# A change to a kernel

A Trainium2 kernel in raw Bass. Each change is traced through the code before it is run; then its result is given, and at the end why.

## The inputs

The reference program's inputs, by name, type and shape:

~~~text
x: float32 [12500, 64]
src: int32 [212500]
dst: int32 [212500]
edge_attr_32: float32 [212500, 32]
L0_gnn_W: float32 [64, 64]
L0_gnn_att_src: float32 [4, 16]
L0_gnn_att_dst: float32 [4, 16]
L0_gnn_bias: float32 [64]
L0_gnn_gamma: float32 [64]
L0_gnn_beta: float32 [64]
L1_gnn_Ws: float32 [3, 64, 64]
L1_gnn_bs: float32 [3, 64]
L1_gnn_W_out: float32 [64, 64]
L1_gnn_b_out: float32 [64]
L2_gnn_W1: float32 [5, 64, 128]
L2_gnn_b1: float32 [5, 128]
L2_gnn_W2: float32 [5, 128, 64]
L2_gnn_b2: float32 [5, 64]
L2_gnn_We1: float32 [5, 32, 64]
L2_gnn_be1: float32 [5, 64]
L2_gnn_We2: float32 [5, 64, 64]
L2_gnn_be2: float32 [5, 64]
L2_gnn_res_w: float32 [5]
L2_gnn_dot_scale: float32 [5]
L2_gnn_ln_g: float32 [5, 64]
L2_gnn_ln_b: float32 [5, 64]
L3_gnn_W: float32 [64, 64]
L3_gnn_gamma: float32 [64]
L3_gnn_beta: float32 [64]
~~~

## The kernel

This version passes the check below. Parts that the changes do not touch are left out, as marked.

~~~python
import concourse.bass as bass
from concourse import mybir
from collections import namedtuple
from contextlib import ExitStack
F32 = mybir.dt.float32
BF16 = mybir.dt.bfloat16
I32 = mybir.dt.int32
F8 = mybir.dt.float8e4
ALU = mybir.AluOpType
ACT = mybir.ActivationFunctionType
AX = mybir.AxisListType
P = 128
G = 8
# ... lines 14 to 68 left out
        self.semaphore, self.count = semaphore, 0
# ... lines 70 to 72 left out
def build(nc, L, src_idx, dst_tiles, dst_groups, x_in, attr, l0_params, l1_params, l2_params,
# ... lines 74 to 82 left out
    with ctx:
# ... lines 84 to 259 left out
        s_turn = sem("s_turn")
        s_idx = [sem(f"s_idx{u}") for u in range(U)]
        s_rows = [sem(f"s_rows{u}") for u in range(U)]
# ... lines 263 to 403 left out
        before = small[:, at:at + P]
# ... lines 405 to 582 left out
        def index_loads(sp, indices, after_rows=None, beside=None):
            for u in range(U):
                sp.dma_start(idx_buf[:, u, :], of_group(indices, u)).then_inc(s_idx[u], 16)
            def body(g, i, u, ahead):
                if beside:
                    beside(g, i, u)
                sp.wait_ge(s_rows[u], (i + 1) * (16 * G))
# ... lines 590 to 594 left out
        def gather(pool, source, slot_rows, wait_free):
            with pool.Fori(0, ITER) as i:
                for u in range(U):
                    pool.wait_ge(s_idx[u], (i + 1) * 16)
                    wait_free(pool, i * U + u, i, u)
                    pool.sem_inc(s_turn, 1)
                    for t in range(G):
# ... lines 602 to 604 left out
                        ).then_inc(s_rows[u], 16)
# ... lines 606 to 615 left out
        def make_onehot(dve, g, to, iota_bank, op=ALU.is_equal):
# ... lines 617 to 686 left out
        def strip_pass(block):
            @block.sync
            def _(sp):
# ... lines 690 to 697 left out
                def strip(s, i, h):
                    for k in range(CHUNKS):
                        sp.wait_ge(s_chunk_used, s * CHUNKS + (k + 1))
                        sp.sem_inc(s_turn, 1)
                        sp.dma_start(hot_words[:, k, :], strip_slice(s + 1, k)).then_inc(s_chunk[k], 16)
                with sp.Fori(0, (NS - 3) // 2) as i:
                    for h in range(2):
                        for n in range(2):
                            u = 2 * h + n
                            sp.wait_ge(s_rows[u], (i + 1) * (16 * G))
                            sp.sem_inc(s_turn, 1)
# ... lines 709 to 713 left out
            def _(pool):
                with pool.Fori(0, FARG // U) as i:
                    for u in range(U):
                        pool.wait_ge(s_idx[u], (i + 1) * 16)
                        pool.wait_ge(s_sum, i * U + (u + 1))
                        pool.sem_inc(s_turn, 1)
                        for t in range(G):
# ... lines 721 to 723 left out
                            ).then_inc(s_rows[u], 16)
# ... lines 725 to 734 left out
            def _(pe):
                N = CHUNKS * OPS
                pe.sem_inc(s_sum, U)
                def expand(s, n):
                    k, q = divmod(n, OPS)
                    if q == 0:
                        pe.wait_ge(s_chunk[k], (s + 1) * 16)
                        pe.sem_inc(s_turn, 1)
# ... lines 743 to 747 left out
                def aggregate(s, n, h):
# ... lines 749 to 752 left out
                    pe.sem_inc(s_turn, 1)
# ... lines 754 to 762 left out
                def far_group(g, i, u):
                    pe.wait_ge(s_rows[u], (i + 1) * (16 * G))
# ... lines 765 to 863 left out
        for counts, by in ((op_of, OPS_A_TURN), (filled_of, FILLED_A_TURN), (own_of, ADDS_A_TURN), (adds_of, ADDS_A_TURN)):
# ... lines 865 to 868 left out
        def work(i, pos, tail=False):
            if pos >= (TAIL if tail else TURN + TURN):
                return None
            if not tail:
                i, pos = i + pos // TURN, pos % TURN
            h, k, f = (REST if tail else CYCLE)[pos]
            m = pos + (TURN * (HS // 2) if tail else 0)
            turns = 0 if tail else i
            def count(counts, by):
                return turns * by + counts[m] if m in counts else None
            common = dict(n=i * TURN + pos, begins=isinstance(i, int) and i * TURN + pos == 0, side=pos % 2, op=count(op_of, OPS_A_TURN),
                          ring=op_of[m] % 2, own=count(own_of, ADDS_A_TURN), adds=count(adds_of, ADDS_A_TURN), added=added_of.get(m, 0),
                          follows_near=is_near(m - 1))
            if f is None:
                c = h * CHUNKS + k
                return Work(near=True, s=i * 2 + h, k=k, g=None, u=None, round=None, tiles=CELLS, slot=c % 2, attr=c % 2,
                            loads=i * CHUNKS + (c // 2 + 1), filled=count(filled_of, FILLED_A_TURN), **common)
            per = 2 * (CHUNKS - 1)
            return Work(near=False, s=None, k=None, g=i * per + f, u=f % U, round=i * (per // U) + (f // U + 1), tiles=G, slot=f % 2,
                        attr=2 + f % 2, loads=i * (per // 2) + (f // 2 + 1), filled=None, **common)
        def pair_of_banks(n):
            return banks[:, n % 2 * 2:n % 2 * 2 + 2, :].rearrange("p b e -> p (b e)")
        def hybrid_pass(block):
            w1, b1 = COLS["l2"](params, "We1"), COLS["l2"](params, "be1")
            w2 = COLS["l2"](params, "We2")
            @block.sync
            def _(sp):
                first = sp.value_load(slice_i[0:1, 0:1], min_val=0, max_val=NG - HF)
                sp.sem_inc(s_slice, 1)
                def indices(g, u):
                    sp.dma_start(idx_buf[:, u, :], of_group(src_idx, first + g)).then_inc(s_idx[u], 16)
                def far_attributes(g, slot):
                    sp.dma_start(attr_buf[:, 2 + slot, :, :].rearrange("p a e -> p (a e)"), of_group(attr, first + g)).then_inc(s_attr[2 + slot], 16)
                def cell_attributes(s, k, slot):
                    sp.dma_start(attr_buf[:, slot, :, :].rearrange("p a e -> p (a e)"),
                                 cell_attr[bass.ds(s, 1), :, k * 2 * P:(k + 1) * 2 * P].rearrange("o p e -> (o p) e")).then_inc(s_attr[slot], 16)
                def hot_chunk(s, k):
                    sp.dma_start(hot_words[:, k, :], strip_slice(s, k)).then_inc(s_chunk[k], 16)
                cell_attributes(0, 0, 0)
                far_attributes(0, 0)
                hot_chunk(0, 0)
                cell_attributes(0, 1, 1)
                far_attributes(1, 1)
                for u in range(U):
                    indices(u, u)
                for k in range(1, CHUNKS):
                    hot_chunk(0, k)
                def next_attributes(w):
                    sp.wait_ge(s_hid, w.n + 1)
                    sp.sem_inc(s_turn, 1)
                    if w.near:
                        k = w.k + 2
                        cell_attributes(w.s + k // CHUNKS, k % CHUNKS, w.slot)
                    else:
                        far_attributes(w.g + 2, w.slot)
                def turn(w, w_ahead, last):
                    if w_ahead and not (last and (w_ahead.k + 2 >= CHUNKS if w_ahead.near else w_ahead.g + 2 >= HF)):
                        next_attributes(w_ahead)
                    if last:
                        return
                    if w.near:
                        sp.wait_ge(s_added, w.n + (1 + AHEAD))
                        sp.sem_inc(s_turn, 1)
                        hot_chunk(w.s + 1, w.k)
                    else:
                        sp.wait_ge(s_rows[w.u], w.round * (16 * G))
                        sp.sem_inc(s_turn, 1)
                        indices(w.g + U, w.u)
                for pos in range(3):
                    next_attributes(work(0, pos))
                with sp.Fori(0, HS // 2) as i:
                    for pos in range(TURN):
                        turn(work(i, pos), work(i, pos + 3), False)
                for pos in range(TAIL):
                    turn(work(HS // 2, pos, True), work(HS // 2, pos + 3, True), True)
            @block.gpsimd
            def _(pool):
                with pool.Fori(0, HF // U) as i:
                    for u in range(U):
                        pool.wait_ge(s_idx[u], (i + 1) * 16)
                        pool.wait_ge(s_msg, i * U + (u + 1))
                        pool.sem_inc(s_turn, 1)
                        for t in range(G):
                            pool.indirect_dma_start(
                                out=edge_rows[:, u, t, :], out_offset=None, in_=table,
                                in_offset=bass.IndirectOffsetOnAxis(ap=idx_buf[:, u, t:t + 1], axis=0),
                            ).then_inc(s_rows[u], 16)
            @block.scalar
            def _(act):
                act.sem_inc(s_edge, 2)
                def copy_hidden(w):
                    act.wait_ge(s_hid, w.n + 1)
                    act.wait_ge(s_edge, w.n + 1)
                    act.activation(hidden[:, w.side, :], bank[4], ACT.Identity, bias=b1).then_inc(s_act_hid, 1)
                def high_part(w):
                    act.wait_ge(s_mult, w.n + 1)
                    act.wait_ge(s_added, w.n + (AHEAD - 1))
                    act.activation(sent[:, w.side, 0:w.tiles, 0:D], products[:, w.side, 0:w.tiles, :], ACT.Copy).then_inc(s_high, 1)
                def middle_part(w):
                    act.wait_ge(s_left, w.n + 1)
                    act.activation(sent[:, w.side, 0:w.tiles, D:2 * D], products[:, w.side, 0:w.tiles, :], ACT.Copy).then_inc(s_middle, 1)
                def turn(w_next, w_ahead):
                    if w_next:
                        high_part(w_next)
                    if w_ahead:
                        copy_hidden(w_ahead)
                    if w_next:
                        middle_part(w_next)
                copy_hidden(work(0, 0))
                copy_hidden(work(0, 1))
                turn(work(0, 0), work(0, 2))
                with act.Fori(0, HS // 2) as i:
                    for pos in range(TURN):
                        turn(work(i, pos + 1), work(i, pos + 3))
                for pos in range(TAIL):
                    turn(work(HS // 2, pos + 1, True), work(HS // 2, pos + 3, True))
            @block.tensor
            def _(pe):
                def hidden_layer(w):
                    pe.wait_ge(s_attr[w.attr], w.loads * 16)
                    if not w.begins:
                        pe.wait_ge(s_act_hid, w.n)
                    for pair in range(2):
                        ins = pe.matmul(bank[4][:, pair * 2 * P:(pair + 1) * 2 * P], w1[:, pair * P:(pair + 1) * P],
                                        attr_buf[:, w.attr, :, :].rearrange("p a e -> p (a e)"), start=True, stop=True)
                    ins.then_inc(s_hid, 1)
                def edge_features(w):
                    pe.wait_ge(s_leaky, w.n + 1)
                    if not w.begins:
                        pe.wait_ge(s_mult, w.n)
                    pe.matmul(bank[5], ones_bf, bias_parts.unsqueeze(1).broadcast_to([P, G, D]), start=True, stop=False)
                    for half in range(2):
                        for pair in range(2):
                            t, at = 4 * half + 2 * pair, (2 * pair + half) * P
                            ins = pe.matmul(bank[5][:, t * D:(t + 2) * D], hidden[:, w.side, at:at + P], w2,
                                            start=False, stop=(half == 1 and pair == 1))
                    ins.then_inc(s_edge, 1)
                def expand(w):
                    pe.wait_ge(s_chunk[w.k], w.s * 16 + 16)
                    pe.sem_inc(s_turn, 1)
                    for part, cells in enumerate((range(0, 4), range(4, CELLS))):
                        pe.wait_ge(s_free, w.op + (part + 1))
                        pe.sem_inc(s_turn, 1)
                        to = pair_of_banks(w.ring + part)
                        for j in cells:
                            for side in range(2):
                                ins = pe.matmul(to[:, j % 4 * 2 * P:j % 4 * 2 * P + 3 * D], hot_buf[:, w.k, j, side * P:(side + 1) * P],
                                                table_parts[:, 2 * (w.k * CELLS + j) + side, :], start=(side == 0), stop=(side == 1))
                        ins.then_inc(s_fill, 1)
                def add_up(w):
                    pe.wait_ge(s_message, w.n + 3)
                    if w.near:
                        if w.k == 0:
                            pe.wait_ge(s_strip, w.s + 1)
                        pe.sem_inc(s_turn, 1)
                        for j in range(CELLS):
                            for half in range(2):
                                ins = pe.matmul(bank[6][:, half * 3 * D:(half + 1) * 3 * D],
                                                hot_buf[:, w.k, j, (2 + half) * P:(3 + half) * P], sent[:, w.side, j, :],
                                                start=(w.k == 0 and j == 0 and half == 0), stop=(w.k == CHUNKS - 1 and j == CELLS - 1),
                                                skip_group_check=True)
                    else:
                        pe.wait_ge(s_hot, w.g + 1)
                        pe.wait_ge(s_free, w.op + 1)
                        for t in range(G):
                            ins = pe.matmul(pair_of_banks(w.ring)[:, 0:3 * D], group_hot[:, w.slot, t, :], sent[:, w.side, t, :],
                                            start=(t == 0), stop=(t == G - 1))
                    ins.then_inc(s_added, 1)
                def turn(w, w_later, w_ahead):
                    if w_ahead:
# ... lines 1039 to 1055 left out
            def _(dve):
# ... lines 1057 to 1080 left out
                def multiply(w):
# ... lines 1082 to 1087 left out
                    else:
                        dve.wait_ge(s_rows[w.u], w.round * (16 * G))
# ... lines 1090 to 1183 left out
        def max_pass(block):
# ... lines 1185 to 1203 left out
            def _(dve):
# ... lines 1205 to 1208 left out
                def split(g, i, u, n):
# ... lines 1210 to 1212 left out
                    if n == 0:
                        dve.wait_ge(s_rows[u], (i + 1) * (16 * G))
# ... lines 1215 to 1299 left out
        def attention_pass(block):
# ... lines 1301 to 1325 left out
            def _(pool):
                def record(n, slot):
                    pool.wait_ge(s_tr_sb, n + 2)
                    pool.wait_ge(s_split, n * 2 + 2)
                    pool.sem_inc(s_turn, 1)
                    for t in range(G):
                        pool.indirect_dma_start(
                            out=records, out_offset=bass.IndirectOffsetOnAxis(ap=idx_buf[:, slot, t:t + 1], axis=0),
                            in_=record_buf[slot][:, t, :], in_offset=None).then_inc(s_rows[slot], 16)
# ... lines 1335 to 1339 left out
                for slot in range(3):
                    pool.wait_ge(s_rows[slot], (THIRDS + (slot > 0)) * 16 * G)
            @block.scalar
            def _(act):
# ... lines 1344 to 1363 left out
                def record(n, slot, used):
                    act.wait_ge(s_tr, n + 4)
                    if used is not None:
                        act.wait_ge(s_rows[slot], used * (16 * G))
# ... lines 1368 to 1371 left out
            def _(dve):
# ... lines 1373 to 1436 left out
                def record(n, slot, used):
                    if used is not None:
                        dve.wait_ge(s_rows[slot], used * (16 * G))
# ... lines 1440 to 1488 left out
        def bring_chunks(block, x, summed=False, clear=False):
            @block.gpsimd
            def _(pool):
                def body(i):
                    if summed:
                        pool.wait_ge(s_ln_sum, i * 2 + 2)
                    for slot in range(2):
                        c = i * 2 + slot
                        pool.wait_ge(s_chunk_t, c + 1)
                        pool.sem_inc(s_turn, 1)
# ... lines 1499 to 1552 left out
        def layer_norm(dve, then, n, x, to, gamma=None, beta=None, signal=None, before=0):
# ... lines 1554 to 1572 left out
        def layer_norm_root(act, n, before=0):
# ... lines 1574 to 1627 left out
        def store_spans(sp, to, source, takes=1):
# ... lines 1629 to 1719 left out
        with nc.Block() as block:
# ... lines 1721 to 1723 left out
            def _(sp):
# ... lines 1725 to 1729 left out
                def strip(s, i, u, more):
                    for k in range(CHUNKS):
                        sp.wait_ge(s_hot_t_sb, s * (2 * CHUNKS) + (2 * k + 4))
                        sp.sem_inc(s_turn, 1)
                        sp.wait_ge(s_dst, s * CHUNKS + (k + 1))
                        sp.sem_inc(s_turn, 1)
# ... lines 1736 to 1738 left out
                        sp.sem_inc(s_turn, 1)
                        sp.dma_start(cell_attr[bass.ds(s, 1), :, k * 2 * P:(k + 1) * 2 * P].rearrange("o p e -> (o p) e"),
                                     attr_buf[:, (u + k) % 2, :, :].rearrange("p a e -> p (a e)")).then_inc(s_spill[(u + k) % 2], 16)
                    if more:
                        sp.wait_ge(s_chunk_x, s * CHUNKS + CHUNKS)
                        sp.sem_inc(s_turn, 1)
# ... lines 1745 to 1757 left out
            def _(pool):
                pool.iota(numbers_256, pattern=[[1, 2 * P]], base=0, channel_multiplier=0,
                          allow_small_or_imprecise_dtypes=True).then_inc(s_pool, 1)
                def strip(s, i, u, last):
                    pool.wait_ge(s_attr[u], (i + 1) * 16)
                    for k in range(CHUNKS):
                        pool.wait_ge(s_tr, s * CHUNKS + (k + 1))
                        pool.sem_inc(s_turn, 1)
# ... lines 1766 to 1769 left out
            def _(dve):
# ... lines 1771 to 1774 left out
                def strip(s, i, u, last):
                    dve.wait_ge(s_attr[u], (i + 1) * 16)
                    for k in range(CHUNKS):
# ... lines 1778 to 1782 left out
                        dve.sem_inc(s_turn, 1)
# ... lines 1784 to 1819 left out
            def _(act):
# ... lines 1821 to 1826 left out
                def strip(s, i, u, last):
                    for k in range(CHUNKS):
                        for part, tiles in enumerate((slice(0, 4), slice(4, 7))):
# ... lines 1830 to 1832 left out
                            act.sem_inc(s_turn, 1)
# ... lines 1834 to 2015 left out
        def between_layers(block, layer):
# ... lines 2017 to 2079 left out
            def _(pool):
                def gamma(j):
                    pool.wait_ge(s_ln_var, j * 4 + 4)
                    pool.sem_inc(s_turn, 1)
                    pool.tensor_tensor(span_of(tmp, j), span_of(tmp, j), over_blocks(ln_g[:, :], D, S), ALU.mult).then_inc(s_scaled, 1)
                def beta(j):
# ... lines 2086 to 2088 left out
                    pool.sem_inc(s_turn, 1)
# ... lines 2090 to 2222 left out
        with nc.Block() as block:
# ... lines 2224 to 2234 left out
            def _(dve):
# ... lines 2236 to 2252 left out
                layer_norm(dve, then, 1, whole(acc), x_outer[:, :, :], signal=s_turn, before=1)
            @block.sync
            def _(sp):
                stores = 0
                for k, q in enumerate(PIECES):
                    sp.wait_ge(s_turn, k + 1)
# ... lines 2259 to 2332 left out
~~~

## The check

Each version is built for the chip and then run in the instruction-level simulator with its race detector on. The run must end, and the outputs must be finite and agree with the reference within bounds. A version can fail by a data race, a semaphore race, a deadlock, NaN or inf, wrong values, a read of memory that it has not written, or a refusal by the build. The simulator fills memory that was never written with NaN and refuses most reads of bytes that still belong to an earlier tile.

## Change 1, to the kernel above

~~~diff
--- before.py
+++ after.py
@@ -953,6 +953,8 @@
                                 out=edge_rows[:, u, t, :], out_offset=None, in_=table,
                                 in_offset=bass.IndirectOffsetOnAxis(ap=idx_buf[:, u, t:t + 1], axis=0),
                             ).then_inc(s_rows[u], 16)
+                        pool.wait_ge(s_rows[u], (i + 1) * (16 * G))
+                        pool.sem_inc(s_turn, 1)
             @block.scalar
             def _(act):
                 act.sem_inc(s_edge, 2)
~~~

### Trace

1. The diff has one hunk, in `hybrid_pass`, in the gpsimd body. After the `for t in range(G)` loop of gathers, still inside `for u in range(U)`, it adds `pool.wait_ge(s_rows[u], (i + 1) * (16 * G))` and `pool.sem_inc(s_turn, 1)`. It touches the semaphores `s_rows[u]` and `s_turn`. No buffer, bank, shape or index changes.

2. Placement. If the wait sat inside the `t` loop, the first gather would leave `s_rows[u]` at 16 while 128 is asked, and Pool would stop. The added lines are indented to the level of `for t in range(G):`, so they run after all eight gathers have been issued.

3. Threshold by hand, with G = 8 and so 16 * G = 128. On trip i = 0 for any u, eight DMAs each carry `.then_inc(s_rows[u], 16)`, which makes 128, and the wait asks 128. On trip i = 5, six rounds give 768 and the wait asks 6 * 128 = 768. On the last trip, i = HF // U - 1, the total is (HF // U) * 128 and the wait asks exactly that. Every threshold can be reached.

4. Does `s_rows[u]` start the pass at zero? Other users in this pass are `sp.wait_ge(s_rows[w.u], w.round * (16 * G))` and `dve.wait_ge(s_rows[w.u], w.round * (16 * G))`. The round is `i * (per // U) + (f // U + 1)`, so the first is 1 and asks 128. They count from the same base as the new line, which closes the point.

5. Can different increments meet the wait? The Trainium skill's DMA page warns that DMAs in flight on one semaphore can mix their partial counts. Here the eight gathers of one group share `s_rows[u]`, but the value asked is the full sum of everything issued on it so far. The round i + 1 gathers for the same u come after the wait on the same Pool program, so the value cannot pass (i + 1) * 128 before the wait is met. No partial count can stand in for another.

6. Deadlock: does completion of those gathers need anything that Pool has yet to do? The gathers read `table` and `idx_buf[:, u, t:t + 1]` and write `edge_rows[:, u, t, :]`. Their gates, `s_idx[u]` at (i + 1) * 16 and `s_msg` at i * U + (u + 1), were already met before issue. The skill's DMA page says that DMA engines do not wait on semaphores, so issued gathers finish by themselves. Pool is merely held until they land.

7. Does holding Pool starve another engine into a cycle? SP reloads an index slot after `s_rows[w.u]` reaches `w.round * (16 * G)`, the value whose arrival also releases Pool. DVE's `multiply` waits for the same value. Neither needs group g + 1 before group g is complete. Pool then reaches group g + 1 with its old gates on `s_idx` and `s_msg`, unchanged. Gathers for different u no longer overlap, which costs time and adds no edge back into a finished group.

8. Memory. No access has moved ahead of a wait. `edge_rows[:, u]` is still overwritten only after the `s_msg` gate, and `idx_buf[:, u]` is still rewritten by SP only after `s_rows[u]`. The additional order can only remove overlaps.

9. `s_turn`. The new line adds HF increments per run of this pass if U divides HF. Does a wait count on it? The printed hybrid code has only `sem_inc(s_turn, 1)`, by SP, Pool and PE, with no wait. The one printed wait is `sp.wait_ge(s_turn, k + 1)` in the last block, whose first value is 1. With the many earlier increments, that wait has meaning only if the semaphore starts again from zero; the lines that reset it are left out. Pool already increments it once per group here, so a reset at the end of this pass would have to follow Pool's program. The new increment lies within that program as well, and its last one comes after the last gather.

10. Legality. Pool waiting on DMA completions appears in `attention_pass` as `pool.wait_ge(s_rows[slot], ...)`, and `(i + 1) * (16 * G)` is a loop-register expression of the form `sp.wait_ge(s_rows[u], (i + 1) * (16 * G))` already uses. The `sem_inc` also separates this wait from the next trip's `pool.wait_ge(s_idx[u], ...)`.

11. Weighing: the riskiest addition is Pool's wait on its own gathers. It is closed by eight `.then_inc(s_rows[u], 16)` issued before it, equal to its threshold on each trip. The unseen reset of `s_turn` leaves a small doubt. The forecast is a pass, with less overlap between gathers.

Verdict before the run: it passes the check (chance of passing: 95 in 100).

### Result

The version passed the check. It also gave the right result on a Trainium2 chip.

## Why change 1 passed

A near version failed with a semaphore race:

~~~text
SemaphoreRace: Pool (I-13321) waits for semaphore $129 s_rows0 >= 16, which can be met by Pool (I-13312) (incremented it to 16) and also by Pool (I-13315) (incremented it to 32): on hardware the wait may pass after either.
~~~

From that version to this one:

~~~diff
--- before.py
+++ after.py
@@ -950,11 +950,10 @@
                         pool.sem_inc(s_turn, 1)
                         for t in range(G):
-                            if t >= 2:
-                                pool.wait_ge(s_rows[u], i * (16 * G) + (t - 1) * 16)
-                                pool.sem_inc(s_turn, 1)
                             pool.indirect_dma_start(
                                 out=edge_rows[:, u, t, :], out_offset=None, in_=table,
                                 in_offset=bass.IndirectOffsetOnAxis(ap=idx_buf[:, u, t:t + 1], axis=0),
                             ).then_inc(s_rows[u], 16)
+                        pool.wait_ge(s_rows[u], (i + 1) * (16 * G))
+                        pool.sem_inc(s_turn, 1)
             @block.scalar
             def _(act):
~~~

The version holds because the added wait asks for the complete sum. Each group issues eight gathers, each with `.then_inc(s_rows[u], 16)`, so with G = 8 round i ends at `(i + 1) * (16 * G)`: 128 on the first. The wait stands after the `t` loop, and the next increments on the same `s_rows[u]` are issued by Pool only after it. Every increment issued so far is therefore needed, and no other set can meet it.

The easiest break was a wait for part of that sum. The near version had one: `if t >= 2:` with `pool.wait_ge(s_rows[u], i * (16 * G) + (t - 1) * 16)`. At i = 0, t = 2 it asks 16 while two gathers, t = 0 and t = 1, are in flight on `s_rows0`. The message says that 16 or more can be met by Pool (I-13312) or by Pool (I-13315), likely those two gathers. The rule comes from the message and from the Trainium skill's DMA page: DMAs sharing a semaphore finish without order, and early completions of one can fill another's count. The wait in this version leaves no gather outside its count. A right result was also obtained on a Trainium2 chip.

The trace in hindsight. The forecast was right. Steps 3 and 5 decided it: eight increments of 16 make 128, the sixth round 768, the last (HF // U) * 128, and nothing further is issued on that semaphore before the wait is met. Step 5 named the very danger the near version met, partial counts, and closed it by the full sum. Steps 6 and 7 rightly found no cycle, since issued DMAs wait on no semaphore. Step 9 rested on left-out lines, the reset of `s_turn`; the pass settles that the extra increments upset no wait in the check.

To carry over. When a wait is added on a semaphore shared by several DMAs in flight, check that its threshold equals the sum of the increments it counts, and that every other increment on the semaphore is ordered after the wait or after the increments it counts.
